# Shared-expert phase: engine assignment of the low-part split of x, and placement of the threshold-count matmul on the tensor engine

A Trainium2 kernel in raw Bass, reviewed for correctness before it was run.

## The reference

~~~python
import numpy as np
import jax
import jax.numpy as jnp
def _softmax(x, axis=-1):
    return jax.nn.softmax(x, axis=axis)
def _gelu(x):
    return jax.nn.gelu(x, approximate=True)
def _silu(x):
    return jax.nn.silu(x)
def _sigmoid(x):
    return jax.nn.sigmoid(x)
def _layernorm(x, axis=-1, eps=1e-05):
    m = jnp.mean(x, axis=axis, keepdims=True)
    v = jnp.var(x, axis=axis, keepdims=True)
    return (x - m) / jnp.sqrt(v + eps)
def _scatter_add(tgt, idx, src, axis=0):
    return tgt.at[idx].add(src)
def _segment_sum(src, seg, n):
    return jax.ops.segment_sum(src, seg, n)
kernel_name = 'mk_audio_tower_d1_tok_aud1d768_r4_ac8391'
def setup_inputs(seed: int=0):
    np.random.seed(seed)
    _w = jnp.asarray
    def _rec_inputs():
        import jax
        import jax.numpy as jnp
        _rk = jax.random.key(seed)
        x = -6.41493e-05 + 1.00002 * jax.random.normal(jax.random.fold_in(_rk, 1), (64, 40000), jnp.float32)
        return x
    x = _rec_inputs()
    def _L0_tok_setup():
        import jax, jax.numpy as jnp
        import numpy as np
        import math
        SR = 4000
        FRAME_LEN = 100
        FRAME_STEP = 160
        N_FILTERS = 40
        N_MFCC = 13
        EMBED = 192
        BATCH = 64
        AUDIO_LEN = 40000
        N_FFT_BINS = FRAME_LEN // 2 + 1
        def _mel_filterbank():
            low_mel = 2595.0 * math.log10(1.0 + 0.0 / 700.0)
            high_mel = 2595.0 * math.log10(1.0 + SR // 2 / 700.0)
            mel_points = np.linspace(low_mel, high_mel, N_FILTERS + 2)
            hz_points = 700.0 * (10.0 ** (mel_points / 2595.0) - 1.0)
            bin_points = np.floor((FRAME_LEN + 1) * hz_points / SR)
            filt = np.zeros((N_FILTERS, N_FFT_BINS), dtype=np.float32)
            for i in range(1, N_FILTERS + 1):
                l, c, r = (bin_points[i - 1], bin_points[i], bin_points[i + 1])
                for j in range(int(l), int(c)):
                    filt[i - 1, j] = (j - l) / (c - l)
                for j in range(int(c), int(r)):
                    filt[i - 1, j] = (r - j) / (r - c)
            return jnp.asarray(filt)
        def _dct_matrix():
            k = np.arange(N_MFCC)[:, None]
            j = np.arange(N_FILTERS)[None, :]
            m = np.cos(np.pi * k * (2 * j + 1) / (2 * N_FILTERS)) * math.sqrt(2.0 / N_FILTERS)
            return jnp.asarray(m.astype(np.float32))
        key = jax.random.key(seed)
        kx, kw = jax.random.split(key)
        x = jax.random.normal(kx, (BATCH, AUDIO_LEN), dtype=jnp.float32)
        bound = 1.0 / math.sqrt(N_MFCC)
        w_proj = jax.random.uniform(kw, (N_MFCC, EMBED), minval=-bound, maxval=bound, dtype=jnp.float32)
        b_proj = jnp.zeros((EMBED,), dtype=jnp.float32)
        return {'x': x, 'mel_filters': _mel_filterbank(), 'dct': _dct_matrix(), 'w_proj': w_proj, 'b_proj': b_proj}
    _L0_tok_all = _L0_tok_setup()
    _L0_tok_in = {k: v for k, v in _L0_tok_all.items() if k in ('mel_filters', 'dct', 'w_proj', 'b_proj')}
    del _L0_tok_all
    def _L0_attn_setup():
        import jax, jax.numpy as jnp
        import numpy as np
        EPS = 1e-06
        H = 12
        def _phi(x):
            return jax.nn.elu(x) + 1.0
        key = jax.random.key(seed)
        k1, k2, k3 = jax.random.split(key, 3)
        B, N, D = (32, 256, 192)
        x = jax.random.normal(k1, (B, N, D), dtype=jnp.float32)
        W_qkv = jax.random.normal(k2, (D, 3 * D), dtype=jnp.float32) * D ** (-0.5)
        W_out = jax.random.normal(k3, (D, D), dtype=jnp.float32) * D ** (-0.5)
        b_out = jnp.zeros((D,), dtype=jnp.float32)
        return {'x': x, 'W_qkv': W_qkv, 'W_out': W_out, 'b_out': b_out}
    _L0_attn_all = _L0_attn_setup()
    _L0_attn_in = {k: v for k, v in _L0_attn_all.items() if k in ('W_qkv', 'W_out', 'b_out')}
    del _L0_attn_all
    def _L0_ffn_setup():
        import math
        import jax, jax.numpy as jnp
        import numpy as np
        B, L, D = (8, 1024, 192)
        E = 16
        TOP_K = 2
        F_EXP = 4 * D
        F_SH = F_EXP * 2 // 4
        key = jax.random.key(seed)
        ks = jax.random.split(key, 8)
        s = lambda fan_in: 1.0 / math.sqrt(fan_in)
        return {'hidden_states': jax.random.normal(ks[0], (B, L, D), jnp.float32), 'gate_weight': jax.random.uniform(ks[1], (E, D), jnp.float32, -s(D), s(D)), 'Wg': jax.random.uniform(ks[2], (E, F_EXP, D), jnp.float32, -s(D), s(D)), 'Wu': jax.random.uniform(ks[3], (E, F_EXP, D), jnp.float32, -s(D), s(D)), 'Wd': jax.random.uniform(ks[4], (E, D, F_EXP), jnp.float32, -s(F_EXP), s(F_EXP)), 'Ws_g': jax.random.uniform(ks[5], (F_SH, D), jnp.float32, -s(D), s(D)), 'Ws_u': jax.random.uniform(ks[6], (F_SH, D), jnp.float32, -s(D), s(D)), 'Ws_d': jax.random.uniform(ks[7], (D, F_SH), jnp.float32, -s(F_SH), s(F_SH))}
    _L0_ffn_all = _L0_ffn_setup()
    _L0_ffn_in = {k: v for k, v in _L0_ffn_all.items() if k in ('gate_weight', 'Wg', 'Wu', 'Wd', 'Ws_g', 'Ws_u', 'Ws_d')}
    del _L0_ffn_all
    return {'x': x, 'L0_tok_mel_filters': _L0_tok_in['mel_filters'], 'L0_tok_dct': _L0_tok_in['dct'], 'L0_tok_w_proj': _L0_tok_in['w_proj'], 'L0_tok_b_proj': _L0_tok_in['b_proj'], 'L0_attn_W_qkv': _L0_attn_in['W_qkv'], 'L0_attn_W_out': _L0_attn_in['W_out'], 'L0_attn_b_out': _L0_attn_in['b_out'], 'L0_ffn_gate_weight': _L0_ffn_in['gate_weight'], 'L0_ffn_Wg': _L0_ffn_in['Wg'], 'L0_ffn_Wu': _L0_ffn_in['Wu'], 'L0_ffn_Wd': _L0_ffn_in['Wd'], 'L0_ffn_Ws_g': _L0_ffn_in['Ws_g'], 'L0_ffn_Ws_u': _L0_ffn_in['Ws_u'], 'L0_ffn_Ws_d': _L0_ffn_in['Ws_d']}
def reference(x, L0_tok_mel_filters, L0_tok_dct, L0_tok_w_proj, L0_tok_b_proj, L0_attn_W_qkv, L0_attn_W_out, L0_attn_b_out, L0_ffn_gate_weight, L0_ffn_Wg, L0_ffn_Wu, L0_ffn_Wd, L0_ffn_Ws_g, L0_ffn_Ws_u, L0_ffn_Ws_d):
    import jax
    import jax.numpy as jnp
    def _L0_tok_ref(x, mel_filters, dct, w_proj, b_proj):
        import jax, jax.numpy as jnp
        import numpy as np
        import math
        SR = 4000
        FRAME_LEN = 100
        FRAME_STEP = 160
        N_FILTERS = 40
        N_MFCC = 13
        EMBED = 192
        BATCH = 64
        AUDIO_LEN = 40000
        N_FFT_BINS = FRAME_LEN // 2 + 1
        def _mel_filterbank():
            low_mel = 2595.0 * math.log10(1.0 + 0.0 / 700.0)
            high_mel = 2595.0 * math.log10(1.0 + SR // 2 / 700.0)
            mel_points = np.linspace(low_mel, high_mel, N_FILTERS + 2)
            hz_points = 700.0 * (10.0 ** (mel_points / 2595.0) - 1.0)
            bin_points = np.floor((FRAME_LEN + 1) * hz_points / SR)
            filt = np.zeros((N_FILTERS, N_FFT_BINS), dtype=np.float32)
            for i in range(1, N_FILTERS + 1):
                l, c, r = (bin_points[i - 1], bin_points[i], bin_points[i + 1])
                for j in range(int(l), int(c)):
                    filt[i - 1, j] = (j - l) / (c - l)
                for j in range(int(c), int(r)):
                    filt[i - 1, j] = (r - j) / (r - c)
            return jnp.asarray(filt)
        def _dct_matrix():
            k = np.arange(N_MFCC)[:, None]
            j = np.arange(N_FILTERS)[None, :]
            m = np.cos(np.pi * k * (2 * j + 1) / (2 * N_FILTERS)) * math.sqrt(2.0 / N_FILTERS)
            return jnp.asarray(m.astype(np.float32))
        B, T = x.shape
        n_frames = 1 + (T - FRAME_LEN) // FRAME_STEP
        idx = jnp.arange(n_frames)[:, None] * FRAME_STEP + jnp.arange(FRAME_LEN)[None, :]
        frames = x[:, idx]
        window = 0.54 - 0.46 * jnp.cos(2.0 * jnp.pi * jnp.arange(FRAME_LEN, dtype=jnp.float32) / (FRAME_LEN - 1))
        windowed = frames * window
        fft = jnp.fft.rfft(windowed, axis=-1)
        power = fft.real ** 2 + fft.imag ** 2
        mel_energies = jnp.einsum('bnf,mf->bnm', power, mel_filters)
        log_energies = jnp.log(mel_energies + 1e-06)
        mfcc = jnp.einsum('bnm,km->bnk', log_energies, dct)
        out = mfcc @ w_proj + b_proj
        return out
    def _L0_attn_ref(x, W_qkv, W_out, b_out):
        import jax, jax.numpy as jnp
        import numpy as np
        EPS = 1e-06
        H = 12
        def _phi(x):
            return jax.nn.elu(x) + 1.0
        B, N, D = x.shape
        d = D // H
        x_ = jnp.pad(x, ((0, 0), (0, 1), (0, 0)))
        qkv = x_ @ W_qkv
        q, k, v = jnp.split(qkv, 3, axis=-1)
        q = q.reshape(B, N + 1, H, d)
        k = k.reshape(B, N + 1, H, d)
        v = v.reshape(B, N + 1, H, d)
        q = _phi(q)
        k = _phi(k)
        kv = jnp.einsum('bshd,bshm->bhdm', k, v)
        z = 1.0 / (jnp.einsum('blhd,bhd->blh', q, k.sum(axis=1)) + EPS)
        out = jnp.einsum('blhd,bhdm,blh->blhm', q, kv, z)
        out = out.reshape(B, N + 1, D)
        out = out @ W_out + b_out
        return out[:, :-1, :]
    def _L0_ffn_ref(hidden_states, gate_weight, Wg, Wu, Wd, Ws_g, Ws_u, Ws_d):
        import math
        import jax, jax.numpy as jnp
        import numpy as np
        B, L, D = (8, 1024, 192)
        E = 16
        TOP_K = 2
        F_EXP = 4 * D
        F_SH = F_EXP * 2 // 4
        b, l, d = hidden_states.shape
        n = b * l
        x = hidden_states.reshape(n, d)
        scores = jax.nn.sigmoid(x @ gate_weight.T)
        capacity = math.ceil(n / E * TOP_K)
        topk_score, topk_ids = jax.lax.top_k(scores.T, capacity)
        xg = x[topk_ids]
        gate = jax.nn.silu(jnp.einsum('ecd,efd->ecf', xg, Wg))
        up = jnp.einsum('ecd,efd->ecf', xg, Wu)
        out = jnp.einsum('ecf,edf->ecd', gate * up, Wd)
        out = out * topk_score[..., None]
        y = jnp.zeros((n, d), x.dtype).at[topk_ids.reshape(-1)].add(out.reshape(-1, d))
        y = y.reshape(b, l, d)
        shared = jax.nn.silu(hidden_states @ Ws_g.T) * (hidden_states @ Ws_u.T) @ Ws_d.T
        return y + shared
    h = _L0_tok_ref(x, L0_tok_mel_filters, L0_tok_dct, L0_tok_w_proj, L0_tok_b_proj)
    h = h + _L0_attn_ref(_layernorm(h, axis=-1), L0_attn_W_qkv, L0_attn_W_out, L0_attn_b_out)
    h = h + _L0_ffn_ref(_layernorm(h, axis=-1), L0_ffn_gate_weight, L0_ffn_Wg, L0_ffn_Wu, L0_ffn_Wd, L0_ffn_Ws_g, L0_ffn_Ws_u, L0_ffn_Ws_d)
    return h
_drawn_inputs = setup_inputs
def setup_inputs(seed=0):
    import zlib
    import numpy as np
    out = dict(_drawn_inputs(seed))
    spreads = {'L0_tok_b_proj': (0.0, 0.326), 'L0_attn_b_out': (0.0, 0.335)}
    factors = {'L0_ffn_gate_weight': 2.821}
    for name, (base, spread) in spreads.items():
        noise = np.random.default_rng([zlib.crc32(name.encode()), seed]).standard_normal(out[name].shape)
        drawn = base * np.exp(spread * noise) if base else spread * noise
        out[name] = jnp.asarray(drawn.astype(out[name].dtype))
    for name, factor in factors.items():
        out[name] = (out[name] * factor).astype(out[name].dtype)
    return out
~~~

## The kernel before

This version passed the check below.

Parts that the change does not touch are left out, as marked.

~~~python
from collections import namedtuple
from contextlib import ExitStack
import concourse.bass as bass
from concourse import mybir
F32 = mybir.dt.float32
F32R = mybir.dt.float32r
BF16 = mybir.dt.bfloat16
I32 = mybir.dt.int32
U32 = mybir.dt.uint32
ALU = mybir.AluOpType
ACT = mybir.ActivationFunctionType
BATCH, FRAMES, FRAME = 64, 250, 100
BINS = 2 * (FRAME // 2 + 1)
MEL = 40
D = 192
DA, DB = 128, 64
HEADS, DH = 12, 16
HA, HB = DA // DH, DB // DH
EXPERTS = 16
FE, FS = 768, 384
TOKENS = BATCH * FRAMES
CAP = 2000
P = 125
TILES = TOKENS // P
GT = 4
G = GT * P
GROUPS = TOKENS // G
ROW = D + EXPERTS
CHUNKS = 128 // EXPERTS
CT = TILES // CHUNKS
CLEN = CT * P
EPS_LOG, EPS_LN, EPS_ATT = 1e-6, 1e-5, 1e-6
OHT = 16
ROUND = float(3 << 22)
Group = namedtuple("Group", "n half par known")
def wait(eng, sem, per, g, off=0, less=0):
    if g.known and per * (g.n - less) + off <= 0:
        return
    eng.wait_ge(sem, (g.n - less) * per + off)
def apart(eng):
    eng.nop(nofuse=True)
# ... lines 42 to 44 left out
def skewed(eng, step):
    STAGES, FIRST = 5, 6
# ... lines 47 to 60 left out
def tower_phase(nc, io, resident):
# ... lines 62 to 65 left out
    with ExitStack() as ctx:
        def sb(name, shape, dt=F32):
            return ctx.enter_context(nc.sbuf_tensor(name, shape, dt))
        def sem(name):
            return ctx.enter_context(nc.semaphore(name))
        bank = [ctx.enter_context(nc.psum_tensor(f"bank{i}", [128, 512], F32)) for i in range(8)]
# ... lines 72 to 145 left out
        KEY_BANK = (2, 3, 4, 2)
        block = ctx.enter_context(nc.Block())
        @block.sync
        def _(sp):
# ... lines 150 to 153 left out
            def step(gs):
                g0, _, _, g3, g4 = gs
                if g0:
                    wait_alone(sp, dft_done, 1, g0, less=1)
                    sp.dma_start(frames[g0.par][:, :], io["framesT"][:, bass.ds(g0.n * G, G)]).then_inc(frames_in[g0.par], 16)
                if g0 and g0.known and g0.n == 4:
# ... lines 160 to 181 left out
        @block.gpsimd
        def _(pool):
            pool.wait_ge(consts_in, 16 * len(loads))
            def step(gs):
                _, g1, _, g3, _ = gs
                if g1:
                    wait(pool, h_ready, 1, g1, 1)
                    wait(pool, h1_ready, 1, g1, less=1)
                    nc.gpsimd.tensor_tensor(hb[g1.par][:, :, :], h[g1.par][:, :, :],
                                            b_out[:, :].unsqueeze(1).to_broadcast([P, GT, D]), ALU.add).then_inc(hb_ready, 1)
                if g3:
                    wait(pool, rstd2_ready, 1, g3, 1)
                    if not g3.known or g3.n >= 2:
                        pool.wait_ge(rows_out[g3.par], g3.half * 16)
                    apart(pool)
                    for j in range(GT):
# ... lines 198 to 202 left out
        def _(pe):
# ... lines 204 to 230 left out
            def queries(g):
                wait(pe, xh_ready, 2, g, 2)
                wait(pe, xl_ready, 2, g, 2)
                for to, c0, m in ((bank[2], 0, DA), (bank[3], DA, DB)):
# ... lines 235 to 239 left out
            def keys(g, j):
                if j < 2:
                    wait(pe, q_ready, 2, g, j + 1)
                if j == 2:
                    wait(pe, x2Tb_ready, 1, g, 1, less=2)
                if j == 3:
                    wait(pe, k_ready, 4, g, 1)
                t = slice(j * P, (j + 1) * P)
                split_product(bank[KEY_BANK[j]][0:P, 0:2 * D], (
                    (xa_h[:, t], wqkv_ah[:, D:3 * D]), (xa_h[:, t], wqkv_al[:, D:3 * D]), (xa_l[:, t], wqkv_ah[:, D:3 * D]),
                    (xb[:, t], wqkv_bh[:, D:3 * D]), (xb[:, t], wqkv_bl[:, D:3 * D]))).then_inc(kv_done, 1)
            def keys_values(g):
                wait(pe, k_ready, 4, g, 4)
# ... lines 253 to 334 left out
        def _(act):
# ... lines 336 to 346 left out
            def key_and_value(g, j):
                wait(act, kv_done, 4, g, j + 1)
                wait(act, k_ready, 4, g)
                nc.scalar.activation(expk[:, j, :], bank[KEY_BANK[j]][0:P, 0:D], ACT.Exp).then_inc(expk_ready, 1)
                wait(act, ktv_done, 1, g, less=1)
                nc.scalar.copy(v[g.par][:, j, 1:D + 1], bank[KEY_BANK[j]][0:P, D:2 * D]).then_inc(v_ready, 1)
            def step(gs):
# ... lines 354 to 358 left out
                if g2:
                    wait(act, xT_done, 1, g2, 1)
                    wait(act, kv_done, 4, g2)
                    nc.scalar.copy(xa_h[:, :], bank[2][:, 0:G]).then_inc(xh_ready, 1)
                    nc.scalar.copy(xb[0:DB, :], bank[3][0:DB, 0:G]).then_inc(xh_ready, 1)
                if g1:
                    wait(act, mel_done, 1, g1, 1)
# ... lines 366 to 372 left out
                if g1:
                    wait(act, proj_done, 1, g1, 1)
                    wait(act, hb_ready, 1, g1, less=1)
                    wait(act, xn_ready, 1, g1, less=1)
                    for b in range(2):
                        last = nc.scalar.copy(h[g1.par][:, 2 * b:2 * b + 2, :],
                                              bank[b][0:P, 0:2 * D].rearrange("p (j c) -> p j c", c=D))
                    last.then_inc(h_ready, 1)
                if g4:
                    wait(act, x2T_done, 1, g4, 1)
                    wait(act, router_done, 1, g4, less=1)
                    if not g4.known or g4.n >= 2:
                        act.wait_ge(xT_out[g4.par], g4.half * 32)
# ... lines 386 to 419 left out
        def _(dve):
# ... lines 421 to 440 left out
            def relu_plus(g, to, src, e, exp_sem, per, off, min_sem, done):
                wait(dve, exp_sem, per, g, off)
                nc.vector.tensor_scalar(e, e, 1.0, None, ALU.min).then_inc(min_sem, 1)
                wait(dve, min_sem, per, g, off)
                nc.vector.scalar_tensor_tensor(out=to, in0=src, scalar=0.0, in1=e, op0=ALU.max, op1=ALU.add).then_inc(done, 1)
# ... lines 446 to 448 left out
            def step(gs):
                _, g1, g2, g3, g4 = gs
                if g2:
                    for n, (to, b, m, hi) in enumerate(((xa_l[:, :], bank[2], DA, xa_h), (xb[DB:128, :], bank[3], DB, xb))):
                        wait(dve, xh_ready, 2, g2, n + 1)
                        nc.vector.tensor_tensor(to, b[0:m, 0:G], hi[0:m, :].bitcast(F32), ALU.subtract).then_inc(xl_ready, 1)
                if g3:
                    wait(dve, ktv_done, 1, g3, 1)
# ... lines 457 to 490 left out
                if g3:
                    for n, (to, b, m, hi) in enumerate(((oa_l[:, :], bank[5], DA, oa_h), (ob[DB:128, :], bank[6], DB, ob))):
                        wait(dve, oh_ready, 2, g3, n + 1)
                        nc.vector.tensor_tensor(to, b[0:m, 0:G], hi[0:m, :].bitcast(F32), ALU.subtract).then_inc(ol_ready, 1)
                if g2:
                    key(g2, 0)
# ... lines 497 to 505 left out
                if g3:
                    wait(dve, wo_done, 1, g3, 1)
                    wait(dve, hb_ready, 1, g3, 1)
                    wait(dve, x2_ready, 1, g3, less=1)
                    if not g3.known or g3.n >= 2:
                        dve.wait_ge(h1_out[g3.par], g3.half * 16)
# ... lines 512 to 521 left out
                if g4:
                    wait(dve, exps_ready, 1, g4, 1)
                    nc.vector.tensor_scalar(sig[:, :, :], exps[:, :, :], 1.0, None, ALU.add).then_inc(sig1_ready, 1)
                    wait(dve, sig1_ready, 1, g4, 1)
                    nc.vector.reciprocal(row[g4.par][:, :, D:ROW], sig[:, :, :]).then_inc(sig_ready, 1)
# ... lines 527 to 538 left out
def shared_phase(nc, io, resident):
    scores_tm, ident = resident["scores_tm"], resident["ident"]
    NF = FS // 128
    BITS = 30
    PAIR = 3
    SEARCH, TIES = 2, 2 + 2 * BITS // PAIR
    DOWN_BANK = (4, 5, 6, 4)
    with ExitStack() as ctx:
        def sb(name, shape, dt=F32):
            return ctx.enter_context(nc.sbuf_tensor(name, shape, dt))
        def sem(name):
            return ctx.enter_context(nc.semaphore(name))
        bank = [ctx.enter_context(nc.psum_tensor(f"sh_bank{i}", [128, 512], F32)) for i in range(8)]
# ... lines 552 to 582 left out
        def over_groups(eng, step):
# ... lines 584 to 590 left out
            for n in range(TIES, GROUPS):
                known(n)
        def later(g, by):
            par = (g.par + by) % 2
            if g.known and not 0 <= g.n + by < GROUPS:
                return None
            return Group(g.n + by, g.half + (g.par + by - par) // 2, par, g.known)
        FIRST = Group(0, 0, 0, True)
        LAST = Group(GROUPS - 1, (GROUPS - 1) // 2, (GROUPS - 1) % 2, True)
        def bit_no(g, n):
            return g.half * PAIR + (n - PAIR * (SEARCH // 2))
        def at(g, n):
            return g.known and g.n == n
        @block.sync
        def _(sp):
            def by_tile(g):
                return io["out"][bass.ds(g.n * G, G), :].rearrange("(j p) c -> p j c", p=P)
            def load_x(g):
                wait_alone(sp, xh_ready, 2, g, less=1)
                wait_alone(sp, xal_ready, 1, g, less=1)
                wait_alone(sp, xbl_ready, 1, g, less=1)
                sp.dma_start(x_a[g.par][:, :], io["x2T"][0:DA, bass.ds(g.n * G, G)]).then_inc(x_in[g.par], 16)
                sp.dma_start(x_b[g.par][:, :], io["x2T"][DA:D, bass.ds(g.n * G, G)]).then_inc(x_in[g.par], 16)
            def load_h1(g):
                wait_alone(sp, y_ready, GT, g, less=1)
                sp.dma_start(h1[g.par][:, :, :], by_tile(g)).then_inc(h1_in[g.par], 16)
            def store(g):
                wait_alone(sp, y_ready, GT, g, GT)
                sp.dma_start(by_tile(g), y[g.par][:, :, :]).then_inc(y_out[g.par], 16)
            load_x(FIRST)
            load_h1(FIRST)
            sp.dma_start(same[:, :], io["same_expert"]).then_inc(mats_in, 16)
            sp.dma_start(before[:, :], io["before"]).then_inc(mats_in, 16)
            def step(g, search):
                if later(g, 1):
                    load_x(later(g, 1))
                if later(g, -1):
                    store(later(g, -1))
                if later(g, 1):
                    load_h1(later(g, 1))
            over_groups(sp, step)
            store(LAST)
            for i in range(2):
                sp.wait_ge(y_out[i], 16 * (GROUPS // 2))
        @block.gpsimd
        def _(pool):
            def x_low(g):
                wait(pool, xh_ready, 2, g, 1)
                wait(pool, gu_done, 2 * NF, g, less=1)
                nc.gpsimd.tensor_tensor(xa_l[g.par][:, :], x_a[g.par][:, :], xa_h[g.par][:, :].bitcast(F32), ALU.subtract).then_inc(xal_ready, 1)
            def h_low(g, f):
                wait(pool, hh_ready, NF, g, f + 1)
                nc.gpsimd.tensor_tensor(h_l[g.par][:, f, :], hf[(g.par + f) % 2][:, :], h_h[g.par][:, f, :].bitcast(F32),
                                        ALU.subtract).then_inc(hl_ready, 1)
            x_low(FIRST)
            def step(g, search):
                h_low(g, 0)
                if later(g, 1):
                    x_low(later(g, 1))
                h_low(g, 1)
                h_low(g, 2)
            over_groups(pool, step)
        @block.tensor
        def _(pe):
            def up(g, f, between=None):
                if f == 0:
                    wait(pe, xal_ready, 1, g, 1)
                    wait(pe, xbl_ready, 1, g, 1)
                s, cols = g.par, slice(f * 128, (f + 1) * 128)
                for w, (a_h, a_l, b_h, b_l) in enumerate(((ga_h, ga_l, gb_h, gb_l), (ua_h, ua_l, ub_h, ub_l))):
                    wait(pe, (silu_ready, hf_ready)[w], NF, g, f - 1)
                    to = bank[2 * ((g.par + f) % 2) + w][:, 0:G]
                    nc.tensor.matmul(to, a_h[:, cols], xa_h[s][:, :], start=True, stop=False)
                    nc.tensor.matmul(to, a_l[:, cols], xa_h[s][:, :], start=False, stop=False)
                    nc.tensor.matmul(to, a_h[:, cols], xa_l[s][:, :], start=False, stop=False)
                    nc.tensor.matmul(to, b_h[:, cols], xb[s][:, :], start=False, stop=False)
                    nc.tensor.matmul(to, b_l[:, cols], xb[s][:, :], start=False, stop=True).then_inc(gu_done, 1)
                    if w == 0 and between is not None:
                        total(between)
            def down(g):
                wait(pe, hl_ready, NF, g, NF)
                for j in range(GT):
                    if j == 0:
                        wait(pe, y_ready, GT, g)
                    if j == 3:
                        wait(pe, y_ready, GT, g, 1)
                    if j == 2:
                        for n in range(2):
                            if at(g, n):
                                pe.wait_ge(s_ready, n + 1)
                        for n in range(4):
                            if at(g, TIES + 4 + n):
                                pe.wait_ge(maps_read, 2 * (n + 1))
                    cols, to = slice(j * P, (j + 1) * P), bank[DOWN_BANK[j]]
                    for f in range(NF):
                        nc.tensor.matmul(to[0:P, 0:2 * D], h_h[g.par][:, f, cols], wd[:, f, :], start=(f == 0), stop=False)
                        last = nc.tensor.matmul(to[0:P, 0:D], h_l[g.par][:, f, cols], wd[:, f, 0:D], start=False, stop=(f == NF - 1))
                    last.then_inc(down_done, 1)
            def total(it):
                pe.wait_ge(count_ready, it + 1)
                nc.tensor.matmul(bank[7][:, 0:1], same[:, :], count[:, :], start=True, stop=True).then_inc(total_done, 1)
            def scores_rows(first):
                if first:
                    pe.wait_ge(y_ready, GT)
                for b in range(first, first + 8):
                    nc.tensor.transpose(bank[6 + b % 8 // 4][:, (b % 4) * P:(b % 4 + 1) * P],
                                        by_piece[:, b * 128:(b + 1) * 128], ident[0:P, 0:P]).then_inc(s_done, 1)
            def map_back(n, src, first):
                pe.wait_ge(y_ready, (TIES + 4 + n) * GT)
                if n:
                    pe.wait_ge(maps_read, 2 * n)
                for b in range(first, first + 8):
                    last = nc.tensor.transpose(bank[6 + b % 8 // 4][0:P, (b % 4) * 128:(b % 4 + 1) * 128],
                                               src[:, b * P:(b + 1) * P], ident[:, :])
                    if b % 4 == 3:
                        last.then_inc(maps_done, 1)
            pe.wait_ge(mats_in, 32)
            def step(g, search):
                up(g, 0, bit_no(g, 1) if search and g.par else None)
                if at(g, TIES + 3):
                    pe.wait_ge(chosen_ready, 1)
                    nc.tensor.matmul(bank[7][:, 3:4], before[:, :], slot[:, CLEN - 1:CLEN], start=True, stop=True).then_inc(offsets_done, 1)
                up(g, 1)
                if later(g, -1):
                    down(later(g, -1))
                if search:
                    total(bit_no(g, 2 * g.par))
                if at(g, 0):
                    pe.wait_ge(by_piece_ready, 1)
                    scores_rows(0)
                if at(g, 1):
                    pe.wait_ge(s_ready, 1)
                    scores_rows(8)
                if at(g, TIES + 1):
                    pe.wait_ge(ties_ready, 1)
                    nc.tensor.matmul(bank[7][:, 1:2], same[:, :], count[:, :], start=True, stop=True)
                    nc.tensor.matmul(bank[7][:, 2:3], before[:, :], ties[:, CLEN - 1:CLEN], start=True, stop=True).then_inc(offsets_done, 1)
                for n, (src, first) in enumerate(((slot_q, 0), (slot_q, 8), (slot_p, 0), (slot_p, 8))):
                    if at(g, TIES + 4 + n):
                        if n == 0:
# ... lines 731 to 736 left out
        def _(act):
            def x_high(g):
                act.wait_ge(x_in[g.par], (g.half + 1) * 32)
                wait(act, gu_done, 2 * NF, g, less=1)
                nc.scalar.copy(xa_h[g.par][:, :], x_a[g.par][:, :]).then_inc(xh_ready, 1)
                nc.scalar.copy(xb[g.par][0:DB, :], x_b[g.par][:, :]).then_inc(xh_ready, 1)
            def gate(g, f):
                m = (g.par + f) % 2
                wait(act, gu_done, 2 * NF, g, 2 * f + 1)
                wait(act, hf_ready, NF, g, f - 1)
                nc.scalar.activation(silu[m][:, :], bank[2 * m][:, 0:G], ACT.Silu).then_inc(silu_ready, 1)
            def h_high(g, f):
                wait(act, hf_ready, NF, g, f + 1)
                wait(act, down_done, GT, g, less=1)
                nc.scalar.copy(h_h[g.par][:, f, :], hf[(g.par + f) % 2][:, :]).then_inc(hh_ready, 1)
            x_high(FIRST)
            def step(g, search):
                gate(g, 0)
                h_high(g, 0)
                gate(g, 1)
                if later(g, 1):
                    x_high(later(g, 1))
                h_high(g, 1)
                gate(g, 2)
                h_high(g, 2)
            over_groups(act, step)
        @block.vector
        def _(dve):
            links = [0]
            def then(instruction):
                links[0] += 1
                instruction.then_inc(link, 1)
                dve.wait_ge(link, links[0])
            def x_low(g):
                wait(dve, xh_ready, 2, g, 2)
                wait(dve, gu_done, 2 * NF, g, less=1)
                nc.vector.tensor_tensor(xb[g.par][DB:128, :], x_b[g.par][:, :], xb[g.par][0:DB, :].bitcast(F32), ALU.subtract).then_inc(xbl_ready, 1)
            def product(g, f):
                m = (g.par + f) % 2
                wait(dve, silu_ready, NF, g, f + 1)
                wait(dve, gu_done, 2 * NF, g, 2 * f + 2)
                wait(dve, hl_ready, NF, g, f - 1)
                nc.vector.tensor_tensor(hf[m][:, :], silu[m][:, :], bank[2 * m + 1][:, 0:G], ALU.mult).then_inc(hf_ready, 1)
            def y_sum(g):
                dve.wait_ge(h1_in[g.par], (g.half + 1) * 16)
                if not g.known or g.n >= 2:
                    dve.wait_ge(y_out[g.par], g.half * 16)
                for j in range(GT):
                    wait(dve, down_done, GT, g, j + 1)
                    wait(dve, y_ready, GT, g, j - 1)
                    nc.vector.tensor_tensor(half_y[j % 2][:, :], bank[DOWN_BANK[j]][0:P, 0:D], h1[g.par][:, j, :], ALU.add).then_inc(half_ready, 1)
                    wait(dve, half_ready, GT, g, j + 1)
                    nc.vector.tensor_tensor(y[g.par][:, j, :], half_y[j % 2][:, :], bank[DOWN_BANK[j]][0:P, D:2 * D], ALU.add).then_inc(y_ready, 1)
            def try_bit(it):
                dve.wait_ge(bit_ready, it + 1)
                nc.vector.tensor_tensor(cand[:, :], thr[:, :], bit[:, :], ALU.bitwise_or).then_inc(cand_ready, 1)
                dve.wait_ge(cand_ready, it + 1)
                nc.vector.tensor_scalar(mark[:, :], s[:, :], cand[:, :].bitcast(F32), None, ALU.is_ge, ALU.add,
                                        accum_out=count[:, :]).then_inc(count_ready, 1)
            def settle_bit(it):
                dve.wait_ge(total_done, it + 1)
                nc.vector.tensor_scalar(keep[:, :], bank[7][:, 0:1], float(CAP), bit_f[:, :], ALU.is_ge, ALU.mult).then_inc(keep_ready, 1)
                dve.wait_ge(keep_ready, it + 1)
                nc.vector.tensor_scalar(bit_f[:, :], bit_f[:, :], 0.5, None, ALU.mult)
                nc.vector.tensor_tensor(thr[:, :], thr[:, :], keep[:, :], ALU.bitwise_or).then_inc(thr_ready, 1)
                dve.wait_ge(thr_ready, it + 1)
                nc.vector.tensor_copy(bit[:, :], bit_f[:, :]).then_inc(bit_ready, 1)
            def rows_read(first):
                for b in range(first, first + 8, 4):
                    dve.wait_ge(s_done, b + 4)
                    last = nc.vector.tensor_copy(s[:, b * P:(b + 4) * P], bank[6 + b % 8 // 4][:, 0:4 * P])
                last.then_inc(s_ready, 1)
            def map_read(n, to, first):
                view = to[:, :, :].rearrange("p e (c b) -> p b c e", b=CT)
                for i in range(2):
                    dve.wait_ge(maps_done, 2 * n + i + 1)
                    b = first + 4 * i
                    nc.vector.tensor_copy(view[:, b:b + 4], bank[6 + i][0:P, :].rearrange(
                        "p (b c e) -> p b c e", b=4, c=CHUNKS)).then_inc(maps_read, 1)
            nc.vector.tensor_copy(by_piece[:, :].rearrange("p (b c e) -> p c b e", b=CT, c=CHUNKS),
                                  scores_tm[:, :, :].rearrange("p (c b) e -> p c b e", b=CT)).then_inc(by_piece_ready, 1)
            nc.vector.memset(zero[:, :], 0.0)
            nc.vector.memset(bit_f[:, :], float(2 ** (BITS - 1)))
            nc.vector.memset(thr[:, :], 0).then_inc(init_set, 1)
            dve.wait_ge(init_set, 1)
            nc.vector.tensor_copy(bit[:, :], bit_f[:, :]).then_inc(bit_ready, 1)
            x_low(FIRST)
            def step(g, search):
                product(g, 0)
                if search:
                    if g.par:
                        settle_bit(bit_no(g, 1))
                    try_bit(bit_no(g, 2 * g.par))
                best = thr[:, :].bitcast(F32)
                if at(g, TIES):
                    dve.wait_ge(thr_ready, BITS)
                    then(nc.vector.tensor_scalar(above[:, :], s[:, :], best, None, ALU.is_gt, ALU.add, accum_out=count[:, :]))
                if at(g, TIES + 1):
                    nc.vector.tensor_tensor_scan(ties[:, :], equal[:, :], zero[:, :].to_broadcast([128, CLEN]), 0.0,
                                                 ALU.add, ALU.add).then_inc(ties_ready, 1)
                if at(g, TIES + 2):
                    then(nc.vector.tensor_tensor(chosen[:, :], chosen[:, :], above[:, :], ALU.add))
                if at(g, TIES + 3):
                    dve.wait_ge(offsets_done, 2)
                    then(nc.vector.tensor_copy(offset[:, :], bank[7][:, 3:4]))
                    then(nc.vector.scalar_tensor_tensor(out=slot[:, :], in0=slot[:, :], scalar=offset[:, :], in1=chosen[:, :],
                                                        op0=ALU.add, op1=ALU.mult))
                if at(g, TIES + 4):
                    nc.vector.scalar_tensor_tensor(out=slot_p[:, :], in0=slot_q[:, :], scalar=float(-P), in1=slot[:, :],
                                                   op0=ALU.mult, op1=ALU.add).then_inc(slots_ready, 1)
                product(g, 1)
                if later(g, -1):
                    y_sum(later(g, -1))
                if later(g, 1):
                    x_low(later(g, 1))
                if search:
                    settle_bit(bit_no(g, 2 * g.par))
                    if not g.par:
                        try_bit(bit_no(g, 1))
                if at(g, 0):
                    rows_read(0)
                if at(g, 1):
                    rows_read(8)
                    dve.wait_ge(s_ready, 2)
                if at(g, TIES):
                    then(nc.vector.tensor_scalar(equal[:, :], s[:, :], best, None, ALU.is_equal))
                if at(g, TIES + 1):
                    dve.wait_ge(offsets_done, 1)
                    then(nc.vector.tensor_scalar(room[:, :], bank[7][:, 1:2], -1.0, float(CAP), ALU.mult, ALU.add))
                    then(nc.vector.tensor_tensor(room[:, :], room[:, :], bank[7][:, 2:3], ALU.subtract))
                    then(nc.vector.scalar_tensor_tensor(out=chosen[:, :], in0=ties[:, :], scalar=room[:, :], in1=equal[:, :],
                                                        op0=ALU.is_le, op1=ALU.mult))
                if at(g, TIES + 2):
                    nc.vector.tensor_tensor_scan(slot[:, :], chosen[:, :], zero[:, :].to_broadcast([128, CLEN]), 0.0,
                                                 ALU.add, ALU.add).then_inc(chosen_ready, 1)
                if at(g, TIES + 3):
                    then(nc.vector.tensor_scalar(slot_q[:, :], slot[:, :], 1.0 / P, -(P // 2 + 1) / P, ALU.mult, ALU.add))
                    then(nc.vector.tensor_scalar(slot_q[:, :], slot_q[:, :], ROUND, ROUND, ALU.add, ALU.subtract))
                for n, (to, first) in enumerate(((resident["slot_q"], 0), (resident["slot_q"], 8),
                                                 (resident["slot_p"], 0), (resident["slot_p"], 8))):
# ... lines 877 to 881 left out
def experts_phase(nc, io, resident):
    ident = resident["ident"]
    NF = FE // 128
    NG = CAP // G
    NCH = TILES // OHT
    AT = {(g, f): c for c, (g, f) in enumerate([(g, f) for g in range(NG - 1) for f in (2, 3, 4)][:NCH])}
    NLOAD, NHIGH = 7, 5
    with ExitStack() as ctx:
        def sb(name, shape, dt=F32):
            return ctx.enter_context(nc.sbuf_tensor(name, shape, dt))
        def sem(name):
            return ctx.enter_context(nc.semaphore(name))
        bank = [ctx.enter_context(nc.psum_tensor(f"ex_bank{i}", [128, 512], F32)) for i in range(8)]
# ... lines 895 to 924 left out
        def over_experts(eng, step):
# ... lines 926 to 935 left out
            known(EXPERTS - 1)
        def later(e, by):
            par = (e.par + by) % 2
            if e.known and e.n + by >= EXPERTS:
# ... lines 940 to 947 left out
        FIRST = Group(0, 0, 0, True)
        LAST = Group(EXPERTS - 1, (EXPERTS - 1) // 2, (EXPERTS - 1) % 2, True)
# ... lines 950 to 964 left out
        @block.gpsimd
        def _(pool):
            def split_low(e, part):
                p = e.par
                wait(pool, high_ready, NHIGH, e, (2, NHIGH)[part])
                if part == 0:
                    for dst, src, hi in ((ga_l, raw_ga, ga_h), (ua_l, raw_ua, ua_h)):
                        nc.gpsimd.tensor_tensor(dst[p][:, :], src[:, :], hi[p][:, :].bitcast(F32), ALU.subtract)
                else:
                    for dst, src, hi in ((gb_l, raw_gb, gb_h), (ub_l, raw_ub, ub_h)):
                        nc.gpsimd.tensor_tensor(dst[p][:, :], src[:, :], hi[p][:, :].bitcast(F32), ALU.subtract)
                    nc.gpsimd.tensor_tensor(wd[p][:, :, D:2 * D], raw_d[:, :, :], wd[p][:, :, 0:D].bitcast(F32),
                                            ALU.subtract).then_inc(split_ready, 1)
            def gather(e, g):
                wait(pool, index_ready, 1, e, 1)
                wait(pool, tr_done, 2 * NG, e, 2 * (g - 1))
                wait(pool, score_ready, NG, e, g - 1)
                apart(pool)
                for j in range(GT):
# ... lines 984 to 987 left out
            def scatter(e, g):
                if g == 0:
                    for i in range(2):
                        wait(pool, added[i], 16 * GT * NG // 2, e)
                for j in range(GT):
                    n = g * GT + j
                    wait(pool, yo_ready, NG * GT, e, n + 1)
                    apart(pool)
                    nc.gpsimd.indirect_dma_start(
                        out=io["out"], out_offset=bass.IndirectOffsetOnAxis(ap=index[e.par][:, n:n + 1], axis=0),
                        in_=yo[g % 2][:, j, :], in_offset=None, compute_op=ALU.add).then_inc(added[g % 2], 16)
            split_low(FIRST, 0)
            split_low(FIRST, 1)
# ... lines 1001 to 1013 left out
            for i in range(2):
                pool.wait_ge(added[i], EXPERTS * 16 * GT * NG // 2)
        @block.tensor
        def _(pe):
# ... lines 1018 to 1027 left out
            def transpose(e, g, part):
                if part == 0:
                    wait(pe, gathered[g % 2], 16 * GT * NG // 2, e, 16 * GT * (g // 2 + 1))
                    wait(pe, xbl_ready, NG, e, g)
                else:
                    wait(pe, xal_ready, NG, e, g + 1)
# ... lines 1034 to 1037 left out
                last.then_inc(tr_done, 1)
            def up(e, g, f):
                if f == 0:
                    wait(pe, split_ready, 1, e, 1)
                    wait(pe, xal_ready, NG, e, g + 1)
                    wait(pe, xbl_ready, NG, e, g + 1)
                p, s, cols = e.par, g % 2, slice(f * 128, (f + 1) * 128)
                for w, (a_h, a_l, b_h, b_l) in enumerate(((ga_h, ga_l, gb_h, gb_l), (ua_h, ua_l, ub_h, ub_l))):
# ... lines 1046 to 1050 left out
                    nc.tensor.matmul(to, b_h[p][:, cols], xb[s][:, :], start=False, stop=False)
                    nc.tensor.matmul(to, b_l[p][:, cols], xb[s][:, :], start=False, stop=True).then_inc(gu_done, 1)
            def down(e, g):
                wait(pe, hl_ready, NG * NF, e, NF * (g + 1))
# ... lines 1055 to 1085 left out
        def _(act):
            def x_high(e, g, part):
                wait(act, tr_done, 2 * NG, e, 2 * g + part + 1)
                wait(act, gu_done, 2 * NF * NG, e, 2 * NF * (g - 1))
                if part == 0:
                    nc.scalar.copy(xa_h[g % 2][:, :], bank[6][:, 0:G]).then_inc(xah_ready, 1)
                else:
                    nc.scalar.copy(xb[g % 2][0:DB, :], bank[6][0:DB, 0:G]).then_inc(xbh_ready, 1)
            def gate(e, g, f):
                wait(act, gu_done, 2 * NF * NG, e, 2 * (NF * g + f) + 1)
                wait(act, hf_ready, NF * NG, e, NF * g + f - 1)
                nc.scalar.activation(silu[f % 2][:, :], bank[2 * (f % 2)][:, 0:G], ACT.Silu).then_inc(silu_ready, 1)
# ... lines 1098 to 1107 left out
            def split_high(e, n):
                if n == 0:
                    wait(act, weights_in, 16 * NLOAD, e, 16 * NLOAD)
                    wait(act, down_done, NG * GT, e, less=1)
                if n < 4:
                    high, raw = ((ga_h, raw_ga), (ua_h, raw_ua), (gb_h, raw_gb), (ub_h, raw_ub))[n]
# ... lines 1114 to 1140 left out
        def _(dve):
# ... lines 1142 to 1155 left out
            def list_end(e):
# ... lines 1157 to 1159 left out
                for i in range(2):
                    wait(dve, added[i], 16 * GT * NG // 2, e, less=1)
                nc.vector.scalar_tensor_tensor(out=index[e.par][:, :], in0=bank[7][0:P, EXPERTS:2 * EXPERTS], scalar=float(P),
                                               in1=place[:, :], op0=ALU.mult, op1=ALU.add).then_inc(index_ready, 1)
            def scores(e, g):
                wait(dve, gathered[g % 2], 16 * GT * NG // 2, e, 16 * GT * (g // 2 + 1))
                apart(dve)
                nc.vector.tensor_copy(score[g % 2][:, :], xg[g % 2][:, :, bass.ds(e.n + D, 1)].rearrange("p j a -> p (j a)")).then_inc(score_ready, 1)
            def x_low(e, g, part):
                if part == 0:
                    wait(dve, xah_ready, NG, e, g + 1)
                    nc.vector.tensor_tensor(xa_l[g % 2][:, :], bank[6][:, 0:G], xa_h[g % 2][:, :].bitcast(F32), ALU.subtract).then_inc(xal_ready, 1)
                else:
                    wait(dve, xbh_ready, NG, e, g + 1)
                    nc.vector.tensor_tensor(xb[g % 2][DB:128, :], bank[6][0:DB, 0:G], xb[g % 2][0:DB, :].bitcast(F32), ALU.subtract).then_inc(xbl_ready, 1)
            def product(e, g, f):
                wait(dve, silu_ready, NF * NG, e, NF * g + f + 1)
                wait(dve, gu_done, 2 * NF * NG, e, 2 * (NF * g + f) + 2)
                wait(dve, hl_ready, NF * NG, e, NF * g + f - 1)
                nc.vector.tensor_tensor(hf[f % 2][:, :], silu[f % 2][:, :], bank[2 * (f % 2) + 1][:, 0:G], ALU.mult).then_inc(hf_ready, 1)
            def h_low(e, g, f):
                wait(dve, hh_ready, NF * NG, e, NF * g + f + 1)
                nc.vector.tensor_tensor(h_l[g % 2][:, f, :], hf[f % 2][:, :], h_h[g % 2][:, f, :].bitcast(F32), ALU.subtract).then_inc(hl_ready, 1)
            def y_sum(e, g):
                wait(dve, added[g % 2], 16 * GT * NG // 2, e, 16 * GT * (g // 2))
# ... lines 1185 to 1221 left out
def audio_tower(nc, io):
    with ExitStack() as ctx:
        def sb(name, shape, dt=F32):
            return ctx.enter_context(nc.sbuf_tensor(name, shape, dt))
# ... lines 1226 to 1232 left out
        with ExitStack() as early:
            def sb_early(name, shape, dt=F32):
                return early.enter_context(nc.sbuf_tensor(name, shape, dt))
# ... lines 1236 to 1244 left out
_IO = ["framesT", "dft", "mel", "dct", "w_proj", "b_proj", "wqkv", "wout", "b_out", "gateT", "wsgT", "wsuT", "wsdT",
       "wgT", "wuT", "wdT", "ident", "same_head", "head_of", "same_expert", "before", "iotas"]
def _constants():
# ... lines 1248 to 1253 left out
    iotas = np.concatenate([np.tile(np.arange(1, P + 1), (P, 1)), np.arange(P)[:, None],
                            np.tile(np.arange(EXPERTS), (P, 1)), np.tile(np.arange(TILES), (P, 1))], axis=1)
# ... lines 1256 to 1287 left out
def kernel(**inputs):
# ... lines 1289 to 1294 left out
    for name in _IO:
        a = np.ascontiguousarray(laid[name])
        arrays[f"in_{name}"] = a
        io[name] = nc.dram_tensor(f"in_{name}", a.shape, mybir.dt.from_np(a.dtype), kind="ExternalInput").ap()
    io["x2T"] = nc.dram_tensor("x2T", (D, TOKENS), F32, kind="Internal").ap()
    io["rows"] = nc.dram_tensor("rows", (TOKENS, ROW), F32, kind="Internal").ap()
    io["out"] = nc.dram_tensor("out", (TOKENS, D), F32, kind="ExternalOutput").ap()
# ... lines 1302 to 1305 left out
~~~

## The change

The change takes the low half of the `xb` split off the vector engine, which already carries the products, the output sums and the threshold search. GpSimd now computes both `xa_l` and the lower 64 partitions of `xb` in one `x_low`, once both high copies from the scalar engine are ready. On the tensor engine, the odd-group count matmul `total(bit_no(g, 1))` moves from between the gate and up products of `up(g, 0)` to just after them. This makes `up` a plain five-matmul-per-bank routine.

~~~diff
--- before.py
+++ after.py
@@ -634,11 +634,12 @@
                 sp.wait_ge(y_out[i], 16 * (GROUPS // 2))
         @block.gpsimd
         def _(pool):
             def x_low(g):
-                wait(pool, xh_ready, 2, g, 1)
+                wait(pool, xh_ready, 2, g, 2)
                 wait(pool, gu_done, 2 * NF, g, less=1)
                 nc.gpsimd.tensor_tensor(xa_l[g.par][:, :], x_a[g.par][:, :], xa_h[g.par][:, :].bitcast(F32), ALU.subtract).then_inc(xal_ready, 1)
+                nc.gpsimd.tensor_tensor(xb[g.par][DB:128, :], x_b[g.par][:, :], xb[g.par][0:DB, :].bitcast(F32), ALU.subtract).then_inc(xbl_ready, 1)
             def h_low(g, f):
                 wait(pool, hh_ready, NF, g, f + 1)
                 nc.gpsimd.tensor_tensor(h_l[g.par][:, f, :], hf[(g.par + f) % 2][:, :], h_h[g.par][:, f, :].bitcast(F32),
                                         ALU.subtract).then_inc(hl_ready, 1)
@@ -651,9 +652,9 @@
                 h_low(g, 2)
             over_groups(pool, step)
         @block.tensor
         def _(pe):
-            def up(g, f, between=None):
+            def up(g, f):
                 if f == 0:
                     wait(pe, xal_ready, 1, g, 1)
                     wait(pe, xbl_ready, 1, g, 1)
                 s, cols = g.par, slice(f * 128, (f + 1) * 128)
@@ -664,10 +665,8 @@
                     nc.tensor.matmul(to, a_l[:, cols], xa_h[s][:, :], start=False, stop=False)
                     nc.tensor.matmul(to, a_h[:, cols], xa_l[s][:, :], start=False, stop=False)
                     nc.tensor.matmul(to, b_h[:, cols], xb[s][:, :], start=False, stop=False)
                     nc.tensor.matmul(to, b_l[:, cols], xb[s][:, :], start=False, stop=True).then_inc(gu_done, 1)
-                    if w == 0 and between is not None:
-                        total(between)
             def down(g):
                 wait(pe, hl_ready, NF, g, NF)
                 for j in range(GT):
                     if j == 0:
@@ -705,9 +704,11 @@
                     if b % 4 == 3:
                         last.then_inc(maps_done, 1)
             pe.wait_ge(mats_in, 32)
             def step(g, search):
-                up(g, 0, bit_no(g, 1) if search and g.par else None)
+                up(g, 0)
+                if search and g.par:
+                    total(bit_no(g, 1))
                 if at(g, TIES + 3):
                     pe.wait_ge(chosen_ready, 1)
                     nc.tensor.matmul(bank[7][:, 3:4], before[:, :], slot[:, CLEN - 1:CLEN], start=True, stop=True).then_inc(offsets_done, 1)
                 up(g, 1)
@@ -766,12 +767,8 @@
             def then(instruction):
                 links[0] += 1
                 instruction.then_inc(link, 1)
                 dve.wait_ge(link, links[0])
-            def x_low(g):
-                wait(dve, xh_ready, 2, g, 2)
-                wait(dve, gu_done, 2 * NF, g, less=1)
-                nc.vector.tensor_tensor(xb[g.par][DB:128, :], x_b[g.par][:, :], xb[g.par][0:DB, :].bitcast(F32), ALU.subtract).then_inc(xbl_ready, 1)
             def product(g, f):
                 m = (g.par + f) % 2
                 wait(dve, silu_ready, NF, g, f + 1)
                 wait(dve, gu_done, 2 * NF, g, 2 * f + 2)
@@ -819,9 +816,8 @@
             nc.vector.memset(bit_f[:, :], float(2 ** (BITS - 1)))
             nc.vector.memset(thr[:, :], 0).then_inc(init_set, 1)
             dve.wait_ge(init_set, 1)
             nc.vector.tensor_copy(bit[:, :], bit_f[:, :]).then_inc(bit_ready, 1)
-            x_low(FIRST)
             def step(g, search):
                 product(g, 0)
                 if search:
                     if g.par:
@@ -846,10 +842,8 @@
                                                    op0=ALU.mult, op1=ALU.add).then_inc(slots_ready, 1)
                 product(g, 1)
                 if later(g, -1):
                     y_sum(later(g, -1))
-                if later(g, 1):
-                    x_low(later(g, 1))
                 if search:
                     settle_bit(bit_no(g, 2 * g.par))
                     if not g.par:
                         try_bit(bit_no(g, 1))
~~~

## The check

The check is the build for the chip, then a run in the instruction-level simulator with its race detector on. The run must end, and the outputs must be finite and agree with the reference within bounds. The ways it can end:

A. it passes
B. a data race: two accesses to the same memory (SBUF, PSUM or DRAM) that nothing orders, a PSUM bank conflict among them
C. a semaphore race: a wait that different increments can meet, or an increment or clear that is not ordered with a wait and can change what the wait sees
D. deadlock or hang: instructions wait on each other for ever, whether the build finds the cycle, the simulator stops, or the run times out
E. NaN or inf turns up in an output or on the way
F. wrong values: finite, but they differ from the reference by more than the check allows
G. a read of memory that was never written or still holds another tile's data, or an access out of bounds
H. the build refuses the kernel: no space, an operand or instruction that the hardware rules do not allow, or a check of the builder such as low-precision accumulation
I. the chip stops the program with an error

## The review, before the run

Notation: n is the group number and a group has 2*NF = 6 `gu_done` increments. `GROUPS` is 32.

**`xb[par]`, rows 0:64 (Act) and 64:128 (now GpSimd).**
- RAW: Act's `x_high` increments `xh_ready` twice, the second time for `xb[0:DB]`. The new `wait(pool, xh_ready, 2, g, 2)` asks for 2n+2, so both copies are done. The old bound 2n+1 would have been too low, and it was raised.
- `x_b` arrives by DMA. Act waits for `x_in` before its copy, so GpSimd is ordered behind the load through `xh_ready`.
- WAR against PE: `wait(pool, gu_done, 2 * NF, g, less=1)` gives 6(n-1), so every `up` matmul of groups up to n-2 has finished. Those were the last readers of this parity.
- WAR of Act's next `x_high` against GpSimd's read of `xb[0:DB]`: PE takes `xbl_ready` before `up(g, 0)`, and Act waits for `gu_done` of that group. The chain is closed.
- The second GpSimd instruction reads nothing the first one wrote, so no wait is needed between them.

**`xbl_ready`.** There was one increment per group from DVE, and there is now one per group from GpSimd. `x_low(FIRST)` plus `x_low(later(g, 1))` for 31 groups makes 32. Both DVE calls and the DVE definition are gone, so there is a single incrementing engine. PE waits for n+1. SP's `load_x` waits for n-1 of both `xal_ready` and `xbl_ready`, so `x_a` and `x_b` are not overwritten early.

**Orderings DVE or PE may have borrowed from the old `x_low`.**
- DVE `product` has its own waits on `silu_ready`, `gu_done` and `hl_ready`.
- `up` writes bank 2m+1 after `hf_ready` ≥ 3n+f-1, which means products through index 3n+f-2, the previous user of that bank. It writes bank 2m after the same bound on `silu_ready`. Neither relied on `xbl_ready` for DVE's progress.
- `down` keeps its `y_ready` waits.
- The DVE search steps wait on `bit_ready`, `cand_ready`, `keep_ready` and `thr_ready`, and the tie steps use `then`.

**Moved `total` and bank 7.**
- Group 3 gives `bit_no` = 1, so PE waits for `count_ready` ≥ 2, set by `try_bit` in DVE's step 2.
- That `try_bit` follows `settle_bit(0)`, which has already read `bank[7][:, 0:1]`, so the new write cannot overtake the read.
- `count` is rewritten only after `total_done`.
- `up(g, 0)` with w=1 no longer runs behind `count_ready`, but `hf_ready` ≥ 3n-1 alone protects its bank.
- `start=True` on bank 7 cannot disturb the open accumulations, which are in banks 0 to 3. `up(g, 0)` is closed by `stop=True` before `total` anyway.

**Deadlock.**
- Odd step on DVE: `product(g, 0)` needs both halves of `up(g, 0)`, then `settle_bit` needs `total`. PE supplies them in exactly that order. The `count_ready` that `total` needs comes from DVE's previous step.
- GpSimd runs `h_low(g, 0)`, `x_low(g+1)`, `h_low(g, 1)`. The new wait is on the second copy in `x_high(g+1)`, which Act issues before `h_high(g, 1)`. That copy needs `x_in`, from SP's `load_x(g+1)`, and `gu_done` ≥ 6n, from earlier groups.
- SP's `load_x(g+1)` needs `x_low` only through group n-1. No cycle forms.

**Legality and numerics.**
- Both SBUF inputs start at partition 0. The output starts at 64 and spans 64 rows, and all operands are in SBUF, so the PSUM ban for GpSimd does not apply.
- GpSimd already writes `xa_l` with the same subtraction and the same `.bitcast(F32)` operand form. The operation itself is unchanged.

**Least trust.** The output of the new GpSimd instruction sits 64 partitions from its inputs, and no GpSimd instruction shown earlier does that. The Trainium skill's "GPSIMD Engine Reference" ties each core to its own 16 partitions, but it states no ban on differing start partitions. "SBUF — State Buffer" takes an operand's partitions from dim 0 of its own access pattern for all four compute engines. A refusal is possible, but nothing shown supports one.

The change may cost or gain time through GpSimd's slower two-input rate, but time is not checked.

Chances: A 0.90, B 0.02, C 0.01, D 0.02, E 0.005, F 0.015, G 0.005, H 0.02, I 0.005.

Forecast: A

## The result

The version failed with a data race.

~~~text
RaceCondition: Serialization hazard (Pool instruction with Q7 core 4 writing SBUF partitions 64-79 then Pool instruction with Q7 core 0 writing SBUF partitions 64-79): the earlier instruction is Pool instruction #166 and engine Pool is only synchronized with Pool instructions through #165 when the current instruction issues; two Q7 cores both reading, or both writing, the same 16 SBUF partitions at the same time can corrupt data and hang the Pool engine (seen on trn2 hardware). Make the Pool engine wait for the earlier instruction's completion before it issues the current one.
Earlier instruction:
I-3235 :  PL TensorTensor wait:S[sh_xh_ready]>=2 out=[dt.float32r@sh_xa_l0_set:[[500, 128], [1, 500]]] in=[dt.float32@sh_x_a0_set:[[500, 128], [1, 500]], dt.float32@sh_xa_h0_set:[[500, 128], [1, 500]]] op=AluOpType.subtract  update:S[sh_xal_ready]++1
Current instruction:
I-3236 :  PL TensorTensor out=[dt.float32r@sh_xb0_set+32000:[[500, 64], [1, 500]]] in=[dt.float32@sh_x_b0_set:[[500, 64], [1, 500]], dt.float32@sh_xb0_set:[[500, 64], [1, 500]]] op=AluOpType.subtract  update:S[sh_xbl_ready]++1
~~~

## The repair

A later version passed the same check. Against the failing version:

~~~diff
--- before.py
+++ after.py
@@ -632,19 +632,21 @@
             store(LAST)
             for i in range(2):
                 sp.wait_ge(y_out[i], 16 * (GROUPS // 2))
         @block.gpsimd
         def _(pool):
             def x_low(g):
                 wait(pool, xh_ready, 2, g, 2)
                 wait(pool, gu_done, 2 * NF, g, less=1)
                 nc.gpsimd.tensor_tensor(xa_l[g.par][:, :], x_a[g.par][:, :], xa_h[g.par][:, :].bitcast(F32), ALU.subtract).then_inc(xal_ready, 1)
+                wait(pool, xal_ready, 1, g, 1)
                 nc.gpsimd.tensor_tensor(xb[g.par][DB:128, :], x_b[g.par][:, :], xb[g.par][0:DB, :].bitcast(F32), ALU.subtract).then_inc(xbl_ready, 1)
+                wait(pool, xbl_ready, 1, g, 1)
             def h_low(g, f):
                 wait(pool, hh_ready, NF, g, f + 1)
                 nc.gpsimd.tensor_tensor(h_l[g.par][:, f, :], hf[(g.par + f) % 2][:, :], h_h[g.par][:, f, :].bitcast(F32),
                                         ALU.subtract).then_inc(hl_ready, 1)
             x_low(FIRST)
             def step(g, search):
                 h_low(g, 0)
                 if later(g, 1):
                     x_low(later(g, 1))
~~~

## Why

The fault is the pair of GpSimd instructions that `x_low` now issues back to back:

`nc.gpsimd.tensor_tensor(xa_l[g.par][:, :], x_a[g.par][:, :], ...).then_inc(xal_ready, 1)`
`nc.gpsimd.tensor_tensor(xb[g.par][DB:128, :], x_b[g.par][:, :], xb[g.par][0:DB, :]...).then_inc(xbl_ready, 1)`

The two write different tensors, and the second reads nothing that the first wrote. The conflict is over which Q7 core touches which 16 partitions.

The first instruction covers 128 partitions, with inputs and output both starting at partition 0. Core k therefore works on partitions 16k to 16k+15, and core 4 writes 64-79. The second has 64 rows, reads from partition 0 and writes from partition 64. By the message, core 0 writes 64-79 here. Core 0 reads 0-15 and stores 64 partitions higher.

No wait stands between the two, so core 0 may begin the second while core 4 is still storing the first. Two cores can then write the same 16 partitions at once. The tool says so: Pool "is only synchronized with Pool instructions through #165", and the earlier instruction is #166.

The trip can be counted. I-3235 waits for `S[sh_xh_ready]>=2`. The bound is 2n+2, so n = 0, and this is `x_low(FIRST)`. The missing `gu_done` wait agrees, since 6(n-1) is negative there and `wait` returns early.

Before the change the shifted write ran on the vector engine. The shared-phase Pool instructions, `xa_l` and `h_l`, started inputs and output at partition 0, so each core stayed in its own slice.

The repair adds two lines. `wait(pool, xal_ready, 1, g, 1)` asks for n+1, the count that the `xa_l` instruction of the same group brings. Pool cannot issue the `xb` instruction until that one is complete. This removes the reported pair. It is a cure, because the instructions no longer overlap, and it is the remedy the message asks for.

`wait(pool, xbl_ready, 1, g, 1)` guards the reverse pair: cores 0 to 3 still storing rows 64-127 of `xb` while cores 4 to 7 begin the next 128-partition instruction.
- After `x_low(FIRST)` that is `h_low(g, 0)` of group 0. It was already ordered, since `hh_ready` ≥ 1 depends on `hf_ready`, then `gu_done`, then `xbl_ready` ≥ 1.
- After `x_low(later(g, 1))` it is `h_low(g, 1)`. That waits for `hh_ready` ≥ 3n+2, which depends on the splits through group n and not on that of n+1. Nothing else ordered that pair.

By this reading both lines are needed, but a version with only the first was not run.

The removed `between` argument, the moved `total` and the raised `xh_ready` bound have nothing to do with the failure. The repair leaves all three as they were, and the version passed. The raised bound is needed for another reason, since GpSimd now reads `xb[0:DB]`.

The evidence does not settle whether values would have gone wrong, because the detector stopped the run at the first pair.

## On a chip

It can go wrong there: the message says that two Q7 cores writing the same 16 partitions at once can corrupt data and hang the Pool engine, "seen on trn2 hardware". The Trainium skill's "GPSIMD Engine Reference" supports the overlap, stating that a core starts the next Pool instruction as soon as its own share is finished, though the harm it records is stale reads rather than colliding writes. This kernel was not run on a chip.

## The review in hindsight

The step that went wrong is "The second GpSimd instruction reads nothing the first one wrote, so no wait is needed between them." It treated GpSimd as one in-order engine on which only a data dependence through the same bytes matters. It did not ask which core writes which partitions in each instruction.

The review held part of what was needed. Under "Least trust" it wrote that the output "sits 64 partitions from its inputs, and no GpSimd instruction shown earlier does that", and that each core is tied to its own 16 partitions. It weighed this only as a possible refusal by the build, and gave the race 0.02.

The code, with the GPSIMD page's statement that consecutive Pool instructions are not a barrier between Q7 cores, was enough to suspect it. `xa_l[g.par][:, :]` spans 128 partitions from 0, so core 4 writes 64-79. In the next line the inputs start at 0 and the output at `DB`, which is 64, so the core that reads 0-15 writes 64-79. No `wait` stands between them.

The same question put to the instruction after `x_low(later(g, 1))` would have led to `h_low(g, 1)`, whose `hh_ready` bound does not cover the new write.

The rest of the tracing of `xb`, `xbl_ready`, bank 7 and the moved `total` is consistent with the repaired version passing with those lines unchanged.

## What to carry to other kernels

When an elementwise instruction moves to GpSimd, compare the start partitions of its inputs and its output. If they differ, cores can read or write outside their usual 16 partitions, and nearby Pool instructions can collide there even on different tensors. Write down which core reads and writes which partitions, for it and for each Pool instruction before or after it that may still be running beside it. Where two cores both read or both write the same slice, or one reads what another wrote, make Pool wait for the earlier instruction's completion semaphore, on both sides of the shifted one.
